# A change to a kernel

A Trainium2 kernel in Tile for eight cores. Each change is traced through the code before it is run; then its result is given, and at the end why.

## The inputs

From the reference program:

~~~python
kernel_name = 'mk_prb_d1_jaxref_r2_63489b'
~~~

The reference program's inputs, by name, type and shape, before any split over the cores:

~~~text
L0_attn_x: bfloat16 [8, 1024, 512]
L0_attn_W_in: bfloat16 [512, 2048]
L0_attn_conv_w: bfloat16 [1024, 1, 4]
L0_attn_conv_b: bfloat16 [1024]
L0_attn_W_x: bfloat16 [1024, 33]
L0_attn_A_log: bfloat16 [1024, 16]
L0_attn_D_param: bfloat16 [1024]
L0_attn_dt_bias: bfloat16 [1024]
L0_attn_W_out: bfloat16 [1024, 512]
L0_ffn_w_gate: bfloat16 [1408, 512]
L0_ffn_w_up: bfloat16 [1408, 512]
L0_ffn_w_down: bfloat16 [512, 1408]
~~~

## The kernel

This version passes the check below.

~~~python
import numpy as np
import concourse.bass as bass
from concourse import mybir
from concourse.libnrt import (
    PhysicalAddress,
    get_dma_mask_from_physical,
    logical_to_physical_core_id,
)
dt = mybir.dt
BF, F32, I32, U16 = dt.bfloat16, dt.float32, dt.int32, dt.uint16
AF = mybir.ActivationFunctionType
ALU = mybir.AluOpType
AX = mybir.AxisListType
GROUPS = [list(range(8))]
CORES = ("core_a", "core_b", "hbm")
MAGIC = 1.5 * 2.0**22
TIE = 1.0 - 2.0**-21
def input_shard_spec():
    return {
        "L0_attn_x": (CORES, None, None),
        "L0_ffn_w_gate": (CORES, None),
        "L0_ffn_w_up": (CORES, None),
        "L0_ffn_w_down": (CORES, None),
    }
def kernel(tc, ins, outs):
    nc = tc.nc
    out = outs[0]
    T, DM, DI, NS, NI = 1024, 512, 1024, 16, 1408
    KD = DI // 128
    KM = DM // 128
    TT = T // 128
    CH = 512
    CHUNKS = [(0, 512), (512, 256), (768, 256)]
    SG = 4
    JB = 88
    x_d = ins["L0_attn_x"]
    cD = nc.dram_tensor("c_rows", [NS, T], BF)
    zD = nc.dram_tensor("z_rows", [128, KD, T], BF)
    xcD = nc.dram_tensor("xc_rows", [128, KD, T], BF)
    ident_d = nc.inline_tensor(np.eye(128, dtype=np.float32), name="ident_f32")
    v, act, pool_e, pe, sp = nc.vector, nc.scalar, nc.gpsimd, nc.tensor, nc.sync
    with (
        tc.sbuf_pool(name="const", bufs=1) as cp,
        tc.psum_pool(name="ps", bufs=1) as pp,
    ):
        def bank(tag, dtype=F32, shape=None):
            bufs = {"g": 3, "bu": 3, "y": 2}[tag]
            if shape is None:
                shape = [128, 512] if dtype == F32 else [128, 1024]
            return pp.tile(shape, dtype, tag=tag, bufs=bufs, name="ps_" + tag)
        rot = [0]
        def anybank(dtype=F32, shape=None):
            rot[0] += 1
            return bank(["bu", "y", "bu", "y", "bu"][rot[0] % 5], dtype, shape)
        ident = cp.tile([128, 128], BF, name="ident")
        pool_e.dma_start(out=ident[:], in_=ident_d[:])
        alog = cp.tile([128, KD * NS], BF, name="alog")
        Aneg = cp.tile([128, KD * NS], F32, name="Aneg")
        cb_b = cp.tile([128, KD], BF, name="cb_b")
        cbias = cp.tile([128, KD], F32, name="cbias")
        dp_b = cp.tile([128, KD], BF, name="dp_b")
        db_b = cp.tile([128, KD], BF, name="db_b")
        dbias = cp.tile([128, KD], F32, name="dbias")
        cw_b = cp.tile([128, KD, 4], BF, name="cw_b")
        wx = cp.tile([128, KD, 33], BF, name="wx")
        diagD = cp.tile([128, KD, 128], BF, name="diagD")
        state = cp.tile([128, KD * NS], F32, name="state")
        xqT = cp.tile([128, KM, T], BF, name="xqT")
        dtt = cp.tile([128, KD, T], BF, name="dtt")
        uT = cp.tile([128, TT, DI], BF, name="uT")
        uTv = uT[:].rearrange("p t (k q) -> p t k q", k=KD)
        Bt = cp.tile([128, TT, NS], F32, name="Bt")
        mine = cp.tile([128, 2112], BF, name="mine")
        def make_diag_b(c0, n, g):
            d = cp.tile([128, CH // 128, SG, 128], BF, name="dB", bufs=NS // SG)
            for t in range(n // 128):
                for s in range(SG):
                    scal = Bt[:, c0 // 128 + t, g * SG + s : g * SG + s + 1]
                    if c0 == 0:
                        v.tensor_scalar(d[:, t, s, :], ident[:], scal, None, ALU.mult)
                    else:
                        act.activation(d[:, t, s, :], ident[:], AF.Copy, scale=scal)
            return d
        def load_c(c0, n, g):
            b = cp.tile([128, SG, CH], BF, name="cB", bufs=NS // SG)
            sp.dma_start(out=b[:, :, 0:n], in_=cD[g * SG : g * SG + SG, c0 : c0 + n].partition_broadcast(128))
            return b
        with tc.sbuf_pool(name="front", bufs=1) as fp:
            xin = fp.tile([128, TT, DM], BF, name="xin")
            for h in range(2):
                sp.dma_start(
                    out=xin[:, 4 * h : 4 * h + 4, :],
                    in_=x_d[0, 512 * h : 512 * h + 512, :].rearrange("(a p) f -> p a f", p=128),
                )
            win_d = ins["L0_attn_W_in"].rearrange("(k p) n -> p k n", p=128)
            winx = fp.tile([128, KM, DI], BF, name="win")
            act.dma_start(out=winx[:], in_=win_d[:, :, 0:DI])
            sp.dma_start(out=cw_b[:], in_=ins["L0_attn_conv_w"].rearrange("(p k) o c -> p k (o c)", k=KD))
            sp.dma_start(out=cb_b[:], in_=ins["L0_attn_conv_b"].rearrange("(p k) -> p k", k=KD))
            sp.dma_start(out=db_b[:], in_=ins["L0_attn_dt_bias"].rearrange("(p k) -> p k", k=KD))
            sp.dma_start(out=dp_b[:], in_=ins["L0_attn_D_param"].rearrange("(p k) -> p k", k=KD))
            sp.dma_start(out=wx[:], in_=ins["L0_attn_W_x"].rearrange("(p k) s -> p k s", k=KD))
            wgu = fp.tile([88, 4, DM], BF, name="wgu")
            sp.dma_start(out=wgu[:, 0:2, :], in_=ins["L0_ffn_w_gate"].rearrange("(e p) f -> p e f", p=88))
            sp.dma_start(out=wgu[:, 2:4, :], in_=ins["L0_ffn_w_up"].rearrange("(e p) f -> p e f", p=88))
            wd = fp.tile([64, NI], BF, name="wd")
            sp.dma_start(out=wd[:], in_=ins["L0_ffn_w_down"][:, :])
            sp.dma_start(out=alog[:], in_=ins["L0_attn_A_log"].rearrange("(p k) s -> p (k s)", k=KD))
            xnT = fp.tile([128, KM, T], BF, name="xnT")
            stats = fp.tile([128, TT, 6], F32, name="stats")
            mv = fp.tile([128, TT, 2], F32, name="mv")
            rstd = fp.tile([128, TT], F32, name="rstd")
            nmr = fp.tile([128, TT], F32, name="nmr")
            xq_scale = fp.tile([128, TT, 32], F32, name="xq_scale")
            xq_rinv = fp.tile([128, TT, 32], F32, name="xq_rinv")
            eps = fp.tile([128, 1], F32, name="eps")
            v.memset(eps[:], 1e-5)
            for h in range(2):
                hs = slice(4 * h, 4 * h + 4)
                for t in range(4 * h, 4 * h + 4):
                    v.bn_stats(stats[:, t, :], xin[:, t, :])
                    v.bn_aggr(mv[:, t, :], stats[:, t, :])
                act.activation(rstd[:, hs], mv[:, hs, 1], AF.Sqrt, bias=eps[:])
                v.reciprocal(rstd[:, hs], rstd[:, hs])
                v.scalar_tensor_tensor(nmr[:, hs], mv[:, hs, 0], -1.0, rstd[:, hs], ALU.mult, ALU.mult)
                for t in range(4 * h, 4 * h + 4):
                    xnb = fp.tile([128, DM], BF, name="xnb", bufs=2)
                    act.activation(xnb[:], xin[:, t, :], AF.Identity, scale=rstd[:, t : t + 1], bias=nmr[:, t : t + 1])
                    tp = bank("g", BF, [128, KM, 128])
                    for k in range(KM):
                        pe.transpose(tp[:, k, :], xnb[:, 128 * k : 128 * k + 128], ident[:])
                    v.tensor_copy(xnT[:, :, 128 * t : 128 * t + 128], tp[:])
            v.tensor_copy(cbias[:], cb_b[:])
            v.tensor_copy(dbias[:], db_b[:])
            wxr = fp.tile([128, KD, 128], BF, name="wxr")
            v.tensor_copy(wxr[:], wx[:, :, 32:33].to_broadcast([128, KD, 128]))
            xc = fp.tile([128, KD, T], BF, name="xc")
            wxv = winx[:].rearrange("p m (q k) -> p m k q", k=KD)
            for k in range(KD):
                cwd = fp.tile([128, 4, 128], BF, name="cwd", bufs=2)
                pool_e.tensor_tensor(
                    cwd[:],
                    ident[:].unsqueeze(1).to_broadcast([128, 4, 128]),
                    cw_b[:, k].unsqueeze(2).to_broadcast([128, 4, 128]),
                    ALU.mult,
                )
                xbp = fp.tile([128, T + 4], BF, name="xbp", bufs=3)
                v.memset(xbp[:, 0:4], 0.0)
                for c in range(2):
                    ps = anybank()
                    for m in range(KM):
                        pe.matmul(ps[:], wxv[:, m, k, :], xnT[:, m, 512 * c : 512 * c + 512], start=(m == 0), stop=(m == KM - 1))
                    (act.copy if c else v.tensor_copy)(xbp[:, 4 + c * 512 : 516 + c * 512], ps[:])
                    ps2 = anybank()
                    for j in range(4):
                        pe.matmul(ps2[:], cwd[:, j, :], xbp[:, 1 + j + c * 512 : 513 + j + c * 512], start=(j == 0), stop=(j == 3))
                    act.activation(xc[:, k, 512 * c : 512 * c + 512], ps2[:], AF.Silu, bias=cbias[:, k : k + 1])
            def quant32(src, dst, nb, P, e_eng, tg, nbuf):
                s3 = src.rearrange("p (b j) -> p b j", j=16)
                t3 = lambda a: a.rearrange("p (b j) -> p b j", j=16)
                scale = fp.tile([128, 32], F32, name=tg + "q_s", bufs=2)[0:P, 0:nb]
                rinv = fp.tile([128, 32], F32, name=tg + "q_r", bufs=2)[0:P, 0:nb]
                va = fp.tile([128, 512], F32, name=tg + "q_v", bufs=nbuf)[0:P, 0 : nb * 16]
                ma = fp.tile([128, 512], F32, name=tg + "q_m", bufs=nbuf)[0:P, 0 : nb * 16]
                v.tensor_reduce(scale, s3, axis=AX.X, op=ALU.max, apply_absolute_value=True)
                v.tensor_scalar(scale, scale, 1.0 / 6.0, 1e-12, ALU.mult, ALU.max)
                v.reciprocal(rinv, scale)
                v.tensor_scalar(rinv, rinv, TIE, None, ALU.mult)
                e_eng.tensor_tensor(t3(va), s3, rinv.unsqueeze(2).to_broadcast([P, nb, 16]), ALU.mult)
                v.tensor_scalar(ma.bitcast(I32), va.bitcast(I32), 0x7F800000, None, ALU.bitwise_and)
                v.tensor_scalar(ma, ma, 1.0, MAGIC, ALU.max, ALU.mult)
                e_eng.tensor_tensor(va, va, ma, ALU.add)
                e_eng.tensor_tensor(va, va, ma, ALU.subtract)
                e_eng.tensor_tensor(dst, t3(va), scale.unsqueeze(2).to_broadcast([P, nb, 16]), ALU.mult)
            mgu = mine[:, 0:1408].rearrange("p (k m j b) -> p k m j b", k=KM, m=2, j=16)
            for m in range(2):
                wq = []
                for e in range(2):
                    wgq = fp.tile([88, DM], BF, name="wgq", bufs=2)
                    quant32(wgu[:, 2 * m + e, :], wgq[:].rearrange("p (b j) -> p b j", j=16), 32, 88, v, "w", 1)
                    wq.append(wgq)
                tp = bank("g", BF, [128, KM, 2, 88])
                for k in range(KM):
                    for e in range(2):
                        pe.transpose(tp[:, k, e, :], wq[e][:, 128 * k : 128 * k + 128], ident[0:88, 0:88])
                for k in range(KM):
                    v.tensor_copy(
                        mgu[:, k, m].rearrange("p j b -> p b j"),
                        tp[:, k].rearrange("p e q -> p (e q)").rearrange("p (b j) -> p b j", j=16),
                    )
            wdq = fp.tile([64, 16, JB], BF, name="wdq")
            for b0 in range(0, JB, 32):
                nb = min(32, JB - b0)
                quant32(wd[:, 16 * b0 : 16 * (b0 + nb)], wdq[:, :, b0 : b0 + nb].rearrange("p j b -> p b j"), nb, 64, v, "w", 1)
            wdqf = wdq[:].rearrange("p j b -> p (j b)")
            tp = bank("g", BF, [128, 11, 64])
            for q in range(11):
                pe.transpose(tp[:, q, :], wdqf[:, 128 * q : 128 * q + 128], ident[0:64, 0:64])
            v.tensor_copy(mine[:, 1408:2112].rearrange("p (q n) -> p q n", n=64), tp[:])
            for t in range(TT):
                xnf = fp.tile([128, DM], F32, name="xnf", bufs=2)
                act.activation(xnf[:], xin[:, t, :], AF.Identity, scale=rstd[:, t : t + 1], bias=nmr[:, t : t + 1])
                xq = fp.tile([128, DM], BF, name="xq", bufs=2)
                quant32(xnf[:], xq[:].rearrange("p (b j) -> p b j", j=16), 32, 128, pool_e, "x", 2)
                tp = bank("g", BF, [128, KM, 128])
                for k in range(KM):
                    pe.transpose(tp[:, k, :], xq[:, 128 * k : 128 * k + 128], ident[:])
                act.copy(xqT[:, :, 128 * t : 128 * t + 128], tp[:])
            for c in range(2):
                cs = slice(c * 512, c * 512 + 512)
                ps = anybank()
                for k in range(KD):
                    pe.matmul(ps[:], wxr[:, k, :], xc[:, k, cs], start=(k == 0), stop=(k == KD - 1))
                for k in range(KD):
                    act.activation(dtt[:, k, cs], ps[:], AF.Softplus, bias=dbias[:, k : k + 1])
                for t in range(c * 4, c * 4 + 4):
                    psb = anybank()
                    for k in range(KD):
                        pe.matmul(psb[:, 0:NS], xc[:, k, 128 * t : 128 * t + 128], wx[:, k, 0:NS], start=(k == 0), stop=(k == KD - 1))
                    v.tensor_copy(Bt[:, t, :], psb[:, 0:NS])
                psc = anybank()
                for k in range(KD):
                    pe.matmul(psc[0:NS, :], wx[:, k, NS : 2 * NS], xc[:, k, cs], start=(k == 0), stop=(k == KD - 1))
                crow = fp.tile([NS, 512], BF, name="crow", bufs=2)
                v.tensor_copy(crow[:], psc[0:NS, :])
                sp.dma_start(out=cD[:, cs], in_=crow[:])
                for k in range(KD):
                    u = fp.tile([128, 512], BF, name="u", bufs=2)
                    v.tensor_tensor(u[:], dtt[:, k, cs], xc[:, k, cs], ALU.mult)
                    tp = anybank(BF, [128, 4, 128])
                    for t in range(4):
                        pe.transpose(tp[:, t, :], u[:, 128 * t : 128 * t + 128], ident[:])
                    (act.copy if k % 2 else v.tensor_copy)(uTv[:, c * 4 : c * 4 + 4, k, :], tp[:])
                if c == 0:
                    act.activation(Aneg[:], alog[:], AF.Exp)
                    v.tensor_scalar(Aneg[:], Aneg[:], -1.0, None, ALU.mult)
                    dB0 = [make_diag_b(0, CHUNKS[0][1], g) for g in range(NS // SG)]
            sp.dma_start(out=xcD[:, :, :], in_=xc[:])
            pool_e.tensor_tensor(
                diagD[:],
                ident[:].unsqueeze(1).to_broadcast([128, KD, 128]),
                dp_b[:].unsqueeze(2).to_broadcast([128, KD, 128]),
                ALU.mult,
            )
            winz = fp.tile([128, KM, DI], BF, name="win")
            sp.dma_start(out=winz[:], in_=win_d[:, :, DI:])
            wzv = winz[:].rearrange("p m (q k) -> p m k q", k=KD)
            for c in range(2):
                cs = slice(c * 512, c * 512 + 512)
                for h in range(2):
                    zt = fp.tile([128, 4, 512], BF, name="zraw", bufs=1)
                    for k in range(4 * h, 4 * h + 4):
                        ps = bank("y")
                        for m in range(KM):
                            pe.matmul(ps[:], wzv[:, m, k, :], xnT[:, m, cs], start=(m == 0), stop=(m == KM - 1))
                        act.copy(zt[:, k - 4 * h, :], ps[:])
                    act.activation(zt[:], zt[:], AF.Silu)
                    sp.dma_start(out=zD[:, 4 * h : 4 * h + 4, cs], in_=zt[:])
        with tc.sbuf_pool(name="main", bufs=1, reuse_waits="tile") as mp:
            every = mp.tile([128, 8, 2112], BF, name="every", tag="big")
            wout = mp.tile([128, KD, DM], BF, name="wout")
            sp.dma_start(out=wout[:], in_=ins["L0_attn_W_out"].rearrange("(p k) n -> p k n", k=KD))
            with tc.collective(replica_groups=GROUPS, shared_outs=[every[:]], sems=1) as cc:
                cc.remote_dma_broadcast_einops(every[:], mine[:], remote_sem=cc.sems[0], repeat="R p f -> S p R f")
                cc.wait_inc(cc.sems[0], 16, acquire=[every[:]])
            ev_gu = every[:, :, 0:1408].rearrange("p r (k m j b) -> p k m j r b", k=KM, m=2, j=16)
            ev_d = every[:, :, 1408:2112].rearrange("p r (q n) -> p q r n", n=64)
            ffnx = mp.tile([128, TT, DM], F32, name="ffnx")
            def ffn_a(t):
                ts_ = slice(128 * t, 128 * t + 128)
                hg = mp.tile([128, NI], BF, name="hg", bufs=1)
                hu = mp.tile([128, NI], BF, name="hu", bufs=1)
                for jg in range(4):
                    for m, dst in ((0, hg), (1, hu)):
                        ps = bank("g")
                        for k in range(KM):
                            pe.matmul(ps[:, 0:352], xqT[:, k, ts_], ev_gu[:, k, m, 4 * jg : 4 * jg + 4], start=(k == 0), stop=(k == KM - 1))
                        act.copy(dst[:, 352 * jg : 352 * jg + 352], ps[:, 0:352])
                act.activation(hg[:], hg[:], AF.Silu)
                hb = mp.tile([128, NI], BF, name="hb", bufs=1)
                v.tensor_tensor(hb[:], hg[:], hu[:], ALU.mult)
                return hb
            def ffn_b(t, hb):
                m1 = mp.tile([128, 704], BF, name="m1", bufs=1)
                m2 = mp.tile([128, 352], BF, name="m2", bufs=1)
                ha = mp.tile([128, NI], BF, name="hm", bufs=1)
                v.tensor_scalar(ha[:].bitcast(U16), hb[:].bitcast(U16), 0x7FFF, None, ALU.bitwise_and)
                v.tensor_tensor(m1[:], ha[:, 0:704], ha[:, 704:], ALU.max)
                v.tensor_tensor(m2[:], m1[:, 0:352], m1[:, 352:], ALU.max)
                v.tensor_tensor(m1[:, 0:176], m2[:, 0:176], m2[:, 176:], ALU.max)
                v.tensor_tensor(m2[:, 0:88], m1[:, 0:88], m1[:, 88:176], ALU.max)
                sc = mp.tile([128, 2, JB], F32, name="sc", bufs=2)
                scb = mp.tile([128, 2, JB], BF, name="scb", bufs=2)
                v.tensor_scalar(sc[:, 0], m2[:, 0:88], 1.0 / 6.0, 1e-12, ALU.mult, ALU.max)
                v.reciprocal(sc[:, 1], sc[:, 0])
                v.tensor_copy(scb[:], sc[:])
                j3 = lambda a: a.rearrange("p (j b) -> p j b", b=JB)
                hv = mp.tile([128, NI], BF, name="hv", bufs=1)
                hm = mp.tile([128, NI], BF, name="hm", bufs=1)
                v.tensor_tensor(j3(hv[:]), j3(hb[:]), scb[:, 1].unsqueeze(1).to_broadcast([128, 16, JB]), ALU.mult)
                v.tensor_scalar(hm[:].bitcast(U16), hv[:].bitcast(U16), 0x7F80, None, ALU.bitwise_and)
                v.tensor_scalar(hm[:], hm[:], 1.0, 96.0, ALU.max, ALU.mult)
                pool_e.tensor_tensor(hv[:], hv[:], hm[:], ALU.add)
                pool_e.tensor_tensor(hv[:], hv[:], hm[:], ALU.subtract)
                v.tensor_tensor(j3(hv[:]), j3(hv[:]), scb[:, 0].unsqueeze(1).to_broadcast([128, 16, JB]), ALU.mult)
                hT = mp.tile([128, 11, 128], BF, name="hT", bufs=1)
                for q0, q1 in ((0, 6), (6, 11)):
                    tp = bank("g", BF, [128, 6, 128])
                    for q in range(q0, q1):
                        pe.transpose(tp[:, q - q0, :], hv[:, 128 * q : 128 * q + 128], ident[:])
                    act.copy(hT[:, q0:q1, :], tp[:, 0 : q1 - q0, :])
                xr = mp.tile([128, DM], BF, name="xr", bufs=2)
                sp.dma_start(out=xr[:], in_=x_d[0, 128 * t : 128 * t + 128, :])
                po = bank("g")
                for q in range(11):
                    pe.matmul(po[:], hT[:, q, :], ev_d[:, q], start=(q == 0), stop=False)
                pe.matmul(po[:], ident[:], xr[:], start=False, stop=True)
                act.copy(ffnx[:, t, :], po[:])
            hbs = {}
            for ci, (c0, n) in enumerate(CHUNKS):
                cs = slice(c0, c0 + n)
                nt, T0 = n // 128, c0 // 128
                last = ci == len(CHUNKS) - 1
                dB = dB0 if ci == 0 else [make_diag_b(c0, n, g) for g in range(NS // SG)]
                cB = [load_c(c0, n, g) for g in range(NS // SG)]
                yg = mp.tile([128, KD, CH], BF, name="yg", bufs=1)
                for k in range(KD):
                    zt = cp.tile([128, CH], BF, name="ztl", bufs=2)
                    sp.dma_start(out=zt[:, 0:n], in_=zD[:, k, cs])
                    xt = cp.tile([128, CH], BF, name="xtl", bufs=2)
                    sp.dma_start(out=xt[:, 0:n], in_=xcD[:, k, cs])
                    yp = bank("y")
                    pe.matmul(yp[:, 0:n], diagD[:, k, :], xt[:, 0:n], start=True, stop=False)
                    for g in range(NS // SG):
                        hh = cp.tile([128, SG, CH], BF, name="hh", bufs=4)
                        for si in range(SG):
                            s = g * SG + si
                            col = k * NS + s
                            dA = cp.tile([128, CH], BF, name="dA", bufs=6)
                            act.activation(dA[:, 0:n], dtt[:, k, cs], AF.Exp, scale=Aneg[:, col : col + 1])
                            bu = bank("bu")
                            for t in range(nt):
                                pe.matmul(bu[:, 128 * t : 128 * t + 128], uTv[:, T0 + t, k, :], dB[g][:, t, si, :], start=True, stop=True)
                            v.tensor_tensor_scan(
                                hh[:, si, 0:n], dA[:, 0:n], bu[:, 0:n],
                                0.0 if ci == 0 else state[:, col : col + 1], ALU.mult, ALU.add,
                            )
                        if not last:
                            act.copy(state[:, k * NS + g * SG : k * NS + g * SG + SG], hh[:, :, n - 1])
                        pool_e.tensor_tensor(hh[:, :, 0:n], hh[:, :, 0:n], cB[g][:, :, 0:n], ALU.mult)
                        for si in range(SG):
                            pe.matmul(yp[:, 0:n], ident[:], hh[:, si, 0:n], start=False, stop=(g == NS // SG - 1 and si == SG - 1))
                    v.tensor_tensor(yg[:, k, 0:n], yp[:, 0:n], zt[:, 0:n], ALU.mult)
                    if ci == 0:
                        ffn_b(k, ffn_a(k))
                ob = mp.tile([128, CH // 128, DM], BF, name="ob", bufs=1)
                for t in range(nt):
                    po = bank("g")
                    for k in range(KD):
                        pe.matmul(po[:], yg[:, k, 128 * t : 128 * t + 128], wout[:, k, :], start=(k == 0), stop=(k == KD - 1))
                    v.tensor_tensor(ob[:, t, :], po[:], ffnx[:, T0 + t, :], ALU.add)
                gath = mp.tile([128, 8, CH // 128, DM], BF, name="gath", tag="big")
                with tc.collective(replica_groups=GROUPS, shared_outs=[gath[:]], sems=1, stream=f"out{ci}") as cc:
                    for arm in tc.SwitchCoreId([mybir.EngineType.Pool], n=128):
                        r = arm.logical % 8
                        root = logical_to_physical_core_id(arm.logical - r, arm.node_id_4)
                        rpa = PhysicalAddress.from_phys(root, node_id=arm.node_id_4)
                        if r:
                            cc.remote_dma(
                                gath[:, r, 0:nt], ob[:, 0:nt], remote_sem=cc.sems[0], pid=rpa.pnc, routing_id=rpa.rid,
                                dma_engine_mask=get_dma_mask_from_physical(int(arm) % 128, root),
                            )
                        else:
                            cc.wait_entry_barrier(synchronizes=[gath[:]])
                            m = 0
                            for q in range(1, 8):
                                qp = logical_to_physical_core_id(arm.logical + q, arm.node_id_4)
                                m += bin(get_dma_mask_from_physical(qp, root)).count("1")
                            cc.wait_inc(cc.sems[0], m, acquire=[gath[:]])
                pid = nc.sync.partition_id()
                o_v = out[:, cs, :].rearrange("r (t p) f -> r p t f", p=128)
                sp.dma_start(out=o_v[0], in_=ob[:, 0:nt])
                for r in range(1, 8):
                    sp.dma_start(out=o_v[r], in_=gath[:, r, 0:nt], cond=(pid < 1))
~~~

## The check

Each version is built for the chip and then run in the instruction-level simulator with its race detector on. The run must end, and the outputs must be finite and agree with the reference within bounds. A version can fail by a data race, a semaphore race, a deadlock, NaN or inf, wrong values, a read of memory that it has not written, or a refusal by the build. The simulator fills memory that was never written with NaN and refuses most reads of bytes that still belong to an earlier tile. Tile gives a tile its slot at its first write; tiles of one tag take their slots in the order in which the code first writes them, while other ready work may be reordered; a deadlock over slots is found when the kernel is built.

## Change 1, to the kernel above

~~~diff
--- before.py
+++ after.py
@@ -1,3 +1,4 @@
+import bisect
 import numpy as np
 import concourse.bass as bass
 from concourse import mybir
@@ -206,56 +207,59 @@
                 for k in range(KM):
                     pe.transpose(tp[:, k, :], xq[:, 128 * k : 128 * k + 128], ident[:])
                 act.copy(xqT[:, :, 128 * t : 128 * t + 128], tp[:])
+            ps_dt = []
             for c in range(2):
                 cs = slice(c * 512, c * 512 + 512)
-                ps = anybank()
+                ps = bank("y")
+                ps_dt.append(ps)
                 for k in range(KD):
                     pe.matmul(ps[:], wxr[:, k, :], xc[:, k, cs], start=(k == 0), stop=(k == KD - 1))
-                for k in range(KD):
-                    act.activation(dtt[:, k, cs], ps[:], AF.Softplus, bias=dbias[:, k : k + 1])
-                for t in range(c * 4, c * 4 + 4):
-                    psb = anybank()
+                psb = bank("bu")
+                for t in range(4):
                     for k in range(KD):
-                        pe.matmul(psb[:, 0:NS], xc[:, k, 128 * t : 128 * t + 128], wx[:, k, 0:NS], start=(k == 0), stop=(k == KD - 1))
-                    v.tensor_copy(Bt[:, t, :], psb[:, 0:NS])
-                psc = anybank()
+                        pe.matmul(psb[:, NS * t : NS * t + NS], xc[:, k, 512 * c + 128 * t : 512 * c + 128 * t + 128], wx[:, k, 0:NS], start=(k == 0), stop=(k == KD - 1))
+                v.tensor_copy(Bt[:, 4 * c : 4 * c + 4, :], psb[:, 0 : 4 * NS].rearrange("p (t s) -> p t s", s=NS))
+                psc = bank("bu")
                 for k in range(KD):
                     pe.matmul(psc[0:NS, :], wx[:, k, NS : 2 * NS], xc[:, k, cs], start=(k == 0), stop=(k == KD - 1))
                 crow = fp.tile([NS, 512], BF, name="crow", bufs=2)
                 v.tensor_copy(crow[:], psc[0:NS, :])
                 sp.dma_start(out=cD[:, cs], in_=crow[:])
+                if c == 0:
+                    dB0 = [make_diag_b(0, CHUNKS[0][1], g) for g in range(NS // SG)]
+            sp.dma_start(out=xcD[:, :, :], in_=xc[:])
+            winz = fp.tile([128, KM, DI], BF, name="win")
+            sp.dma_start(out=winz[:], in_=win_d[:, :, DI:])
+            wzv = winz[:].rearrange("p m (q k) -> p m k q", k=KD)
+            for c in range(2):
+                cs = slice(c * 512, c * 512 + 512)
+                for h in range(2):
+                    zt = fp.tile([128, 4, 512], BF, name="zs", bufs=2)
+                    for k in range(4 * h, 4 * h + 4):
+                        ps = bank("bu")
+                        for m in range(KM):
+                            pe.matmul(ps[:], wzv[:, m, k, :], xnT[:, m, cs], start=(m == 0), stop=(m == KM - 1))
+                        act.activation(zt[:, k - 4 * h, :], ps[:], AF.Silu)
+                    sp.dma_start(out=zD[:, 4 * h : 4 * h + 4, cs], in_=zt[:])
+            for c in range(2):
+                cs = slice(c * 512, c * 512 + 512)
+                for k in range(KD):
+                    act.activation(dtt[:, k, cs], ps_dt[c][:], AF.Softplus, bias=dbias[:, k : k + 1])
                 for k in range(KD):
                     u = fp.tile([128, 512], BF, name="u", bufs=2)
                     v.tensor_tensor(u[:], dtt[:, k, cs], xc[:, k, cs], ALU.mult)
-                    tp = anybank(BF, [128, 4, 128])
+                    tp = bank("bu", BF, [128, 4, 128])
                     for t in range(4):
                         pe.transpose(tp[:, t, :], u[:, 128 * t : 128 * t + 128], ident[:])
-                    (act.copy if k % 2 else v.tensor_copy)(uTv[:, c * 4 : c * 4 + 4, k, :], tp[:])
-                if c == 0:
-                    act.activation(Aneg[:], alog[:], AF.Exp)
-                    v.tensor_scalar(Aneg[:], Aneg[:], -1.0, None, ALU.mult)
-                    dB0 = [make_diag_b(0, CHUNKS[0][1], g) for g in range(NS // SG)]
-            sp.dma_start(out=xcD[:, :, :], in_=xc[:])
+                    v.tensor_copy(uTv[:, c * 4 : c * 4 + 4, k, :], tp[:])
+            act.activation(Aneg[:], alog[:], AF.Exp)
+            v.tensor_scalar(Aneg[:], Aneg[:], -1.0, None, ALU.mult)
             pool_e.tensor_tensor(
                 diagD[:],
                 ident[:].unsqueeze(1).to_broadcast([128, KD, 128]),
                 dp_b[:].unsqueeze(2).to_broadcast([128, KD, 128]),
                 ALU.mult,
             )
-            winz = fp.tile([128, KM, DI], BF, name="win")
-            sp.dma_start(out=winz[:], in_=win_d[:, :, DI:])
-            wzv = winz[:].rearrange("p m (q k) -> p m k q", k=KD)
-            for c in range(2):
-                cs = slice(c * 512, c * 512 + 512)
-                for h in range(2):
-                    zt = fp.tile([128, 4, 512], BF, name="zraw", bufs=1)
-                    for k in range(4 * h, 4 * h + 4):
-                        ps = bank("y")
-                        for m in range(KM):
-                            pe.matmul(ps[:], wzv[:, m, k, :], xnT[:, m, cs], start=(m == 0), stop=(m == KM - 1))
-                        act.copy(zt[:, k - 4 * h, :], ps[:])
-                    act.activation(zt[:], zt[:], AF.Silu)
-                    sp.dma_start(out=zD[:, 4 * h : 4 * h + 4, cs], in_=zt[:])
         with tc.sbuf_pool(name="main", bufs=1, reuse_waits="tile") as mp:
             every = mp.tile([128, 8, 2112], BF, name="every", tag="big")
             wout = mp.tile([128, KD, DM], BF, name="wout")
@@ -266,99 +270,170 @@
             ev_gu = every[:, :, 0:1408].rearrange("p r (k m j b) -> p k m j r b", k=KM, m=2, j=16)
             ev_d = every[:, :, 1408:2112].rearrange("p r (q n) -> p q r n", n=64)
             ffnx = mp.tile([128, TT, DM], F32, name="ffnx")
-            def ffn_a(t):
-                ts_ = slice(128 * t, 128 * t + 128)
-                hg = mp.tile([128, NI], BF, name="hg", bufs=1)
-                hu = mp.tile([128, NI], BF, name="hu", bufs=1)
-                for jg in range(4):
-                    for m, dst in ((0, hg), (1, hu)):
-                        ps = bank("g")
-                        for k in range(KM):
-                            pe.matmul(ps[:, 0:352], xqT[:, k, ts_], ev_gu[:, k, m, 4 * jg : 4 * jg + 4], start=(k == 0), stop=(k == KM - 1))
-                        act.copy(dst[:, 352 * jg : 352 * jg + 352], ps[:, 0:352])
-                act.activation(hg[:], hg[:], AF.Silu)
-                hb = mp.tile([128, NI], BF, name="hb", bufs=1)
-                v.tensor_tensor(hb[:], hg[:], hu[:], ALU.mult)
-                return hb
-            def ffn_b(t, hb):
-                m1 = mp.tile([128, 704], BF, name="m1", bufs=1)
+            NG = NS // SG
+            slots = [(ci, k, g, si) for ci in range(len(CHUNKS)) for k in range(KD) for g in range(NG) for si in range(SG)]
+            PER = KD * NS
+            SLOT_US = {512: 1.5, 256: 0.62, 128: 0.34}
+            stime = [0.0]
+            for ci, _, _, _ in slots:
+                stime.append(stime[-1] + SLOT_US[CHUNKS[ci][1]])
+            events = {}
+            def at(slot, fn):
+                events.setdefault(max(slot, 0), []).append(fn)
+            def at_us(t, fn):
+                at(min(bisect.bisect_left(stime, t), len(slots) + 40), fn)
+            dBs = {(0, g): dB0[g] for g in range(NG)}
+            cBs, dAs, bus, hhs, yps, xts, zts, ygs, obs = {}, {}, {}, {}, {}, {}, {}, {}, {}
+            ffn_t = {}
+            def ctx(ci):
+                c0, n = CHUNKS[ci]
+                return c0, n, slice(c0, c0 + n), n // 128, c0 // 128
+            def do_exp(j):
+                ci, k, g, si = slots[j]
+                c0, n, cs, nt, T0 = ctx(ci)
+                col = k * NS + g * SG + si
+                dA = cp.tile([128, CH], BF, name="dA", bufs=8)
+                act.activation(dA[:, 0:n], dtt[:, k, cs], AF.Exp, scale=Aneg[:, col : col + 1])
+                dAs[j] = dA
+            def do_bu(j):
+                ci, k, g, si = slots[j]
+                c0, n, cs, nt, T0 = ctx(ci)
+                bu = bank("bu")
+                for t in range(nt):
+                    pe.matmul(bu[:, 128 * t : 128 * t + 128], uTv[:, T0 + t, k, :], dBs[ci, g][:, t, si, :], start=True, stop=True)
+                bus[j] = bu
+            def do_scan(j):
+                ci, k, g, si = slots[j]
+                c0, n, cs, nt, T0 = ctx(ci)
+                col = k * NS + g * SG + si
+                if si == 0:
+                    hhs[j // SG] = cp.tile([128, SG, CH], BF, name="hh", bufs=4)
+                v.tensor_tensor_scan(
+                    hhs[j // SG][:, si, 0:n], dAs.pop(j)[:, 0:n], bus.pop(j)[:, 0:n],
+                    0.0 if ci == 0 else state[:, col : col + 1], ALU.mult, ALU.add,
+                )
+            def do_hc(G):
+                ci, k, g, _ = slots[G * SG]
+                c0, n, cs, nt, T0 = ctx(ci)
+                hh = hhs[G]
+                if ci + 1 < len(CHUNKS):
+                    pool_e.tensor_copy(state[:, k * NS + g * SG : k * NS + g * SG + SG], hh[:, :, n - 1])
+                final = G >= len(slots) // SG - 2
+                (v if final else pool_e).tensor_tensor(hh[:, :, 0:n], hh[:, :, 0:n], cBs[ci, g][:, :, 0:n], ALU.mult)
+            def do_yacc(G, si):
+                ci, k, g, _ = slots[G * SG]
+                c0, n, cs, nt, T0 = ctx(ci)
+                if g == 0 and si == 0:
+                    yps[ci, k] = bank("y")
+                    pe.matmul(yps[ci, k][:, 0:n], diagD[:, k, :], xts.pop((ci, k))[:, 0:n], start=True, stop=False)
+                pe.matmul(yps[ci, k][:, 0:n], ident[:], hhs[G][:, si, 0:n], start=False, stop=(g == NG - 1 and si == SG - 1))
+                if si == SG - 1:
+                    hhs.pop(G)
+            def do_yg(ci, k):
+                c0, n, cs, nt, T0 = ctx(ci)
+                if k == 0:
+                    ygs[ci] = mp.tile([128, KD, CH], BF, name="yg", bufs=1)
+                v.tensor_tensor(ygs[ci][:, k, 0:n], yps.pop((ci, k))[:, 0:n], zts.pop((ci, k))[:, 0:n], ALU.mult)
+            def do_loads(ci, k):
+                c0, n, cs, nt, T0 = ctx(ci)
+                zts[ci, k] = cp.tile([128, CH], BF, name="ztl", bufs=2)
+                sp.dma_start(out=zts[ci, k][:, 0:n], in_=zD[:, k, cs])
+                xts[ci, k] = cp.tile([128, CH], BF, name="xtl", bufs=2)
+                sp.dma_start(out=xts[ci, k][:, 0:n], in_=xcD[:, k, cs])
+            def ffn_mm(t, u):
+                jg, m = u // 2, u % 2
+                if u == 0:
+                    ffn_t[t] = {
+                        "h0": mp.tile([128, NI], BF, name="hg", bufs=2),
+                        "h1": mp.tile([128, NI], BF, name="hu", bufs=2),
+                    }
+                ps = bank("g")
+                for k in range(KM):
+                    pe.matmul(ps[:, 0:352], xqT[:, k, 128 * t : 128 * t + 128], ev_gu[:, k, m, 4 * jg : 4 * jg + 4], start=(k == 0), stop=(k == KM - 1))
+                ffn_t[t]["ps", u] = ps
+            def ffn_ev(t, u):
+                jg, m = u // 2, u % 2
+                act.copy(ffn_t[t][f"h{m}"][:, 352 * jg : 352 * jg + 352], ffn_t[t].pop(("ps", u))[:, 0:352])
+            def ffn_silu(t):
+                act.activation(ffn_t[t]["h0"][:], ffn_t[t]["h0"][:], AF.Silu)
+            def ffn_q1(t):
+                d = ffn_t[t]
+                hb = d["hb"] = mp.tile([128, NI], BF, name="hb", bufs=1)
+                v.tensor_tensor(hb[:], d["h0"][:], d["h1"][:], ALU.mult)
+            def ffn_q2(t):
+                d = ffn_t[t]
+                ha = d["ha"] = mp.tile([128, NI], BF, name="hm", bufs=1)
+                m1 = d["m1"] = mp.tile([128, 704], BF, name="m1", bufs=1)
+                v.tensor_scalar(ha[:].bitcast(U16), d["hb"][:].bitcast(U16), 0x7FFF, None, ALU.bitwise_and)
+                v.tensor_tensor(m1[:], ha[:, 0:704], ha[:, 704:], ALU.max)
+            def ffn_q3(t):
+                d = ffn_t[t]
+                m1 = d["m1"]
                 m2 = mp.tile([128, 352], BF, name="m2", bufs=1)
-                ha = mp.tile([128, NI], BF, name="hm", bufs=1)
-                v.tensor_scalar(ha[:].bitcast(U16), hb[:].bitcast(U16), 0x7FFF, None, ALU.bitwise_and)
-                v.tensor_tensor(m1[:], ha[:, 0:704], ha[:, 704:], ALU.max)
                 v.tensor_tensor(m2[:], m1[:, 0:352], m1[:, 352:], ALU.max)
                 v.tensor_tensor(m1[:, 0:176], m2[:, 0:176], m2[:, 176:], ALU.max)
                 v.tensor_tensor(m2[:, 0:88], m1[:, 0:88], m1[:, 88:176], ALU.max)
-                sc = mp.tile([128, 2, JB], F32, name="sc", bufs=2)
-                scb = mp.tile([128, 2, JB], BF, name="scb", bufs=2)
+                sc = d["sc"] = mp.tile([128, 2, JB], F32, name="sc", bufs=1)
                 v.tensor_scalar(sc[:, 0], m2[:, 0:88], 1.0 / 6.0, 1e-12, ALU.mult, ALU.max)
-                v.reciprocal(sc[:, 1], sc[:, 0])
-                v.tensor_copy(scb[:], sc[:])
-                j3 = lambda a: a.rearrange("p (j b) -> p j b", b=JB)
-                hv = mp.tile([128, NI], BF, name="hv", bufs=1)
-                hm = mp.tile([128, NI], BF, name="hm", bufs=1)
-                v.tensor_tensor(j3(hv[:]), j3(hb[:]), scb[:, 1].unsqueeze(1).to_broadcast([128, 16, JB]), ALU.mult)
-                v.tensor_scalar(hm[:].bitcast(U16), hv[:].bitcast(U16), 0x7F80, None, ALU.bitwise_and)
+            def ffn_q4(t):
+                d = ffn_t[t]
+                scb = d["scb"] = mp.tile([128, 2, JB], BF, name="scb", bufs=2)
+                v.reciprocal(d["sc"][:, 1], d["sc"][:, 0])
+                v.tensor_copy(scb[:], d["sc"][:])
+            j3 = lambda a: a.rearrange("p (j b) -> p j b", b=JB)
+            def ffn_q5(t):
+                d = ffn_t[t]
+                hv = d["hv"] = mp.tile([128, NI], BF, name="hv", bufs=2)
+                v.tensor_tensor(j3(hv[:]), j3(d["hb"][:]), d["scb"][:, 1].unsqueeze(1).to_broadcast([128, 16, JB]), ALU.mult)
+            def ffn_q6(t):
+                d = ffn_t[t]
+                hm = d["hm"] = mp.tile([128, NI], BF, name="hm", bufs=1)
+                v.tensor_scalar(hm[:].bitcast(U16), d["hv"][:].bitcast(U16), 0x7F80, None, ALU.bitwise_and)
                 v.tensor_scalar(hm[:], hm[:], 1.0, 96.0, ALU.max, ALU.mult)
-                pool_e.tensor_tensor(hv[:], hv[:], hm[:], ALU.add)
-                pool_e.tensor_tensor(hv[:], hv[:], hm[:], ALU.subtract)
-                v.tensor_tensor(j3(hv[:]), j3(hv[:]), scb[:, 0].unsqueeze(1).to_broadcast([128, 16, JB]), ALU.mult)
-                hT = mp.tile([128, 11, 128], BF, name="hT", bufs=1)
-                for q0, q1 in ((0, 6), (6, 11)):
-                    tp = bank("g", BF, [128, 6, 128])
-                    for q in range(q0, q1):
-                        pe.transpose(tp[:, q - q0, :], hv[:, 128 * q : 128 * q + 128], ident[:])
-                    act.copy(hT[:, q0:q1, :], tp[:, 0 : q1 - q0, :])
-                xr = mp.tile([128, DM], BF, name="xr", bufs=2)
-                sp.dma_start(out=xr[:], in_=x_d[0, 128 * t : 128 * t + 128, :])
-                po = bank("g")
-                for q in range(11):
-                    pe.matmul(po[:], hT[:, q, :], ev_d[:, q], start=(q == 0), stop=False)
-                pe.matmul(po[:], ident[:], xr[:], start=False, stop=True)
-                act.copy(ffnx[:, t, :], po[:])
-            hbs = {}
-            for ci, (c0, n) in enumerate(CHUNKS):
-                cs = slice(c0, c0 + n)
-                nt, T0 = n // 128, c0 // 128
-                last = ci == len(CHUNKS) - 1
-                dB = dB0 if ci == 0 else [make_diag_b(c0, n, g) for g in range(NS // SG)]
-                cB = [load_c(c0, n, g) for g in range(NS // SG)]
-                yg = mp.tile([128, KD, CH], BF, name="yg", bufs=1)
-                for k in range(KD):
-                    zt = cp.tile([128, CH], BF, name="ztl", bufs=2)
-                    sp.dma_start(out=zt[:, 0:n], in_=zD[:, k, cs])
-                    xt = cp.tile([128, CH], BF, name="xtl", bufs=2)
-                    sp.dma_start(out=xt[:, 0:n], in_=xcD[:, k, cs])
-                    yp = bank("y")
-                    pe.matmul(yp[:, 0:n], diagD[:, k, :], xt[:, 0:n], start=True, stop=False)
-                    for g in range(NS // SG):
-                        hh = cp.tile([128, SG, CH], BF, name="hh", bufs=4)
-                        for si in range(SG):
-                            s = g * SG + si
-                            col = k * NS + s
-                            dA = cp.tile([128, CH], BF, name="dA", bufs=6)
-                            act.activation(dA[:, 0:n], dtt[:, k, cs], AF.Exp, scale=Aneg[:, col : col + 1])
-                            bu = bank("bu")
-                            for t in range(nt):
-                                pe.matmul(bu[:, 128 * t : 128 * t + 128], uTv[:, T0 + t, k, :], dB[g][:, t, si, :], start=True, stop=True)
-                            v.tensor_tensor_scan(
-                                hh[:, si, 0:n], dA[:, 0:n], bu[:, 0:n],
-                                0.0 if ci == 0 else state[:, col : col + 1], ALU.mult, ALU.add,
-                            )
-                        if not last:
-                            act.copy(state[:, k * NS + g * SG : k * NS + g * SG + SG], hh[:, :, n - 1])
-                        pool_e.tensor_tensor(hh[:, :, 0:n], hh[:, :, 0:n], cB[g][:, :, 0:n], ALU.mult)
-                        for si in range(SG):
-                            pe.matmul(yp[:, 0:n], ident[:], hh[:, si, 0:n], start=False, stop=(g == NS // SG - 1 and si == SG - 1))
-                    v.tensor_tensor(yg[:, k, 0:n], yp[:, 0:n], zt[:, 0:n], ALU.mult)
-                    if ci == 0:
-                        ffn_b(k, ffn_a(k))
-                ob = mp.tile([128, CH // 128, DM], BF, name="ob", bufs=1)
-                for t in range(nt):
-                    po = bank("g")
-                    for k in range(KD):
-                        pe.matmul(po[:], yg[:, k, 128 * t : 128 * t + 128], wout[:, k, :], start=(k == 0), stop=(k == KD - 1))
-                    v.tensor_tensor(ob[:, t, :], po[:], ffnx[:, T0 + t, :], ALU.add)
+            def ffn_q7(t, op):
+                d = ffn_t[t]
+                pool_e.tensor_tensor(d["hv"][:], d["hv"][:], d["hm"][:], op)
+            def ffn_q8(t):
+                d = ffn_t[t]
+                v.tensor_tensor(j3(d["hv"][:]), j3(d["hv"][:]), d["scb"][:, 0].unsqueeze(1).to_broadcast([128, 16, JB]), ALU.mult)
+            def ffn_tr(t, h):
+                d = ffn_t[t]
+                if h == 0:
+                    d["hT"] = mp.tile([128, 11, 128], BF, name="hT", bufs=1)
+                    d["xr"] = mp.tile([128, DM], BF, name="xr", bufs=1)
+                    sp.dma_start(out=d["xr"][:], in_=x_d[0, 128 * t : 128 * t + 128, :])
+                q0, q1 = ((0, 6), (6, 11))[h]
+                tp = d["tp", h] = bank("g", BF, [128, 6, 128])
+                for q in range(q0, q1):
+                    pe.transpose(tp[:, q - q0, :], d["hv"][:, 128 * q : 128 * q + 128], ident[:])
+            def ffn_trc(t, h):
+                d = ffn_t[t]
+                q0, q1 = ((0, 6), (6, 11))[h]
+                act.copy(d["hT"][:, q0:q1, :], d.pop(("tp", h))[:, 0 : q1 - q0, :])
+            def ffn_dn(t, i):
+                d = ffn_t[t]
+                if i == 0:
+                    d["po"] = bank("g")
+                for q in range(4 * i, min(4 * i + 4, 11)):
+                    pe.matmul(d["po"][:], d["hT"][:, q, :], ev_d[:, q], start=(q == 0), stop=False)
+                if i == 2:
+                    pe.matmul(d["po"][:], ident[:], d["xr"][:], start=False, stop=True)
+            def ffn_out(t):
+                act.copy(ffnx[:, t, :], ffn_t.pop(t)["po"][:])
+            def wo_mm(ci, t, k0, k1):
+                po = obs.get((ci, t))
+                if po is None:
+                    po = obs[ci, t] = bank("g")
+                for k in range(k0, k1):
+                    pe.matmul(po[:], ygs[ci][:, k, 128 * t : 128 * t + 128], wout[:, k, :], start=(k == 0), stop=(k == KD - 1))
+            def wo_add(ci, t):
+                c0, n, cs, nt, T0 = ctx(ci)
+                if t == 0:
+                    obs[ci] = mp.tile([128, CH // 128, DM], BF, name="ob", bufs=1)
+                v.tensor_tensor(obs[ci][:, t, :], obs.pop((ci, t))[:], ffnx[:, T0 + t, :], ALU.add)
+            def deliver(ci):
+                c0, n, cs, nt, T0 = ctx(ci)
+                ob = obs[ci]
                 gath = mp.tile([128, 8, CH // 128, DM], BF, name="gath", tag="big")
                 with tc.collective(replica_groups=GROUPS, shared_outs=[gath[:]], sems=1, stream=f"out{ci}") as cc:
                     for arm in tc.SwitchCoreId([mybir.EngineType.Pool], n=128):
@@ -382,3 +457,77 @@
                 sp.dma_start(out=o_v[0], in_=ob[:, 0:nt])
                 for r in range(1, 8):
                     sp.dma_start(out=o_v[r], in_=gath[:, r, 0:nt], cond=(pid < 1))
+            NSL = len(slots)
+            LEXP, LBU = 6, 2
+            for j, (ci, k, g, si) in enumerate(slots):
+                G = j // SG
+                if si == 0 and g == 0:
+                    at(j - 10, lambda ci=ci, k=k: do_loads(ci, k))
+                if k == 0 and si == 0:
+                    if ci:
+                        def mk(ci=ci, g=g):
+                            c0, n = CHUNKS[ci]
+                            dBs[ci, g] = make_diag_b(c0, n, g)
+                        at(j - 16 + SG - LBU + 1, mk)
+                    at(j - 16 + 8 if ci else 0, lambda ci=ci, g=g: cBs.__setitem__((ci, g), load_c(CHUNKS[ci][0], CHUNKS[ci][1], g)))
+                if si == SG - 1:
+                    at(j + 1, lambda G=G: do_hc(G))
+                    for i in range(SG):
+                        at(j + SG + 2 + i, lambda G=G, i=i: do_yacc(G, i))
+                    if g == NG - 1:
+                        at(j + 2 * SG + 3, lambda ci=ci, k=k: do_yg(ci, k))
+            t0 = 12.0
+            for t in range(TT):
+                b = t0 + 23.5 * t
+                for u in range(8):
+                    at_us(b + 2.9 * u, lambda t=t, u=u: ffn_mm(t, u))
+                    at_us(b + 2.9 * u + 2.5, lambda t=t, u=u: ffn_ev(t, u))
+                at_us(b + 24.5, lambda t=t: ffn_silu(t))
+                for i, f in enumerate((ffn_q1, ffn_q2, ffn_q3, ffn_q4, ffn_q5, ffn_q6)):
+                    at_us(b + 30 + 1.5 * i, lambda t=t, f=f: f(t))
+                at_us(b + 40, lambda t=t: ffn_q7(t, ALU.add))
+                at_us(b + 46, lambda t=t: ffn_q7(t, ALU.subtract))
+                at_us(b + 54, lambda t=t: ffn_q8(t))
+                for h in range(2):
+                    at_us(b + 57 + 1.5 * h, lambda t=t, h=h: ffn_tr(t, h))
+                    at_us(b + 59 + 1.5 * h, lambda t=t, h=h: ffn_trc(t, h))
+                for i in range(3):
+                    at_us(b + 63 + 1.5 * i, lambda t=t, i=i: ffn_dn(t, i))
+                at_us(b + 69, lambda t=t: ffn_out(t))
+            for ci, (c0, n) in enumerate(CHUNKS):
+                nt = n // 128
+                if ci + 1 < len(CHUNKS):
+                    b = stime[(ci + 1) * PER + 3 * SG + 4]
+                    if ci == 0:
+                        b = max(b, t0 + 23.5 * 6 + 69)
+                    for t in range(nt):
+                        for h in range(2):
+                            at_us(b + 4 * t + 2 * h, lambda ci=ci, t=t, h=h: wo_mm(ci, t, 4 * h, 4 * h + 4))
+                        at_us(b + 4 * t + 5, lambda ci=ci, t=t: wo_add(ci, t))
+                    e = b + 4 * nt + 5
+                    if ci == 0:
+                        e = max(e, t0 + 23.5 * 7 + 73)
+                    at_us(e, lambda ci=ci: deliver(ci))
+                else:
+                    for k in range(KD):
+                        jj = ci * PER + 16 * k + 15 + 2 * SG + 4
+                        for t in range(nt):
+                            at(jj, lambda ci=ci, t=t, k=k: wo_mm(ci, t, k, k + 1))
+                    for t in range(nt):
+                        at(NSL + 40 + t, lambda ci=ci, t=t: wo_add(ci, t))
+                    at(NSL + 50, lambda ci=ci: deliver(ci))
+            ET = mybir.EngineType
+            with tc.manual_schedule(engines={ET.PE, ET.Activation, ET.DVE, ET.Pool}):
+                for j in range(LEXP):
+                    do_exp(j)
+                for j in range(LBU):
+                    do_bu(j)
+                for j in range(max(NSL, max(events) + 1)):
+                    if j + LEXP < NSL:
+                        do_exp(j + LEXP)
+                    if j + LBU < NSL:
+                        do_bu(j + LBU)
+                    if j < NSL:
+                        do_scan(j)
+                    for fn in events.pop(j, ()):
+                        fn()
~~~

### Trace

1. The diff, hunk by hunk.
   - `import bisect`.
   - Front: `ps_dt` keeps two "y" banks. B goes into columns `NS * t` of one "bu" bank, with one copy into `Bt`. z uses "bu" banks with Silu straight from PSUM into `zs` (bufs=2). Softplus, u and uT move after z, and `Aneg` moves after those.
   - Main: the chunk loop becomes small functions. Tags touched: dA (8), hg/hu (2), hv (2), sc (1), xr (1), and hb, hm, m1, m2, hT, yg and ob at 1. The PSUM tags stay g 3, bu 3, y 2. `state` copies move to Pool.
   - Tail: an event table `at`/`at_us` places the functions in slots 0 to 383 and beyond. All are issued in `manual_schedule` for PE, Activation, DVE and Pool.

2. Do the four B groups in one bank corrupt each other? Group t runs its eight matmuls k=0..7 to the end before group t+1 starts. The columns are 0-15, 16-31, 32-47 and 48-63. The Trainium skill's PSUM page says a `first_mm` matmul clears bits, not data, over the bank. Finished sums therefore survive, and the columns are disjoint. This closes.

3. Do the held "y" banks starve the front? `ps_dt` holds both "y" banks until Softplus. In between, psb, psc, z and the u transposes all call `bank("bu")`, and no third "y" tile is written before Softplus reads. `dB0` needs only `Bt` and `ident`. `Aneg` is written before the first `do_exp`. This closes.

4. Do bu, dA and hh keep enough slots in program order? Trip j issues exp(j+6), bu(j+2) and scan(j).
   - bu: trip 0 writes bu 2 while 0 and 1 are held, which makes 3. In trip 100, bu 102 takes the slot that scan 99 freed. The rule is that bu(j+2) needs scan(j-1).
   - dA: at most seven are live of 8.
   - hh: group G is first written at slot 4G and last read at 4G+12, while group G+4 starts at 4G+16, so four suffice.
   - All three close.

5. Do the FFN single buffers turn over? Offsets from b, with a period of 23.5:
   - hb is live 30 to 36.
   - hm serves ha at 31.5, then is live 37.5 to 46; the next ha comes at 55.
   - hT is live 57 to 66, and the next is at 80.5.
   - hg is live 0 to 30, and its slot returns at 47.
   - hv is live 36 to 61.5, and its slot returns at 83.
   - These close.

6. Does dB or cB for chunk 1 overtake its readers? `mk` for g runs at slot 115+4g. The last `do_bu` reading dB(0,g) is for slot 115+4g and is issued in trip 113+4g. cB(1,g) loads at 120+4g, after `do_hc` at 116+4g. Both close.

7. Do the g banks run out? The three FFN-tail tiles (tp0, tp1, po) do not pile up with more than one gate/up tile beyond the three banks. Around time 235, wo_mm tiles 2 and 3 and tp0 of t=7 are held when `ffn_tr(7,1)` comes up, just before `wo_add(0,2)` in the same slot 198. PE may have to pause for that add. DVE needs only scan 198, and bu 198 was issued in trip 196, so the pause ends by itself.

8. Does the single `yg` slot turn over? The writer is `ygs[ci] = mp.tile([128, KD, CH], BF, name="yg", bufs=1)`, first written by the multiply in `do_yg(ci, 0)`. The readers are `wo_mm`, through `ygs[ci][:, k, 128 * t : 128 * t + 128]`.
   - Writer for ci=1, k=0: the group's last slot is j = 128 + 15 = 143, and `at(j + 2 * SG + 3, ...)` gives slot 154.
   - Readers for ci=0: `b = stime[(ci + 1) * PER + 3 * SG + 4]` is stime[144] = 192 + 16·0.62 = 201.92. It is then raised by `b = max(b, t0 + 23.5 * 6 + 69)` to 12 + 141 + 69 = 222.
   - The first `wo_mm(0,0)` is at 222: (222-192)/0.62 = 48.4, so slot 128 + 49 = 177. The last, t=3 and h=1, is at 222 + 12 + 2 = 236: 70.97, so slot 199.
   - The new yg tile is thus written in trip 154, while the old tile's reads are issued in trips 177 to 199.

9. Can the engines get past that? `manual_schedule` names both PE and DVE, so each follows the written order.
   - DVE runs scan(154), then meets `do_yg(1, 0)`. It needs the slot of `ygs[0]`, whose release depends on all 32 chunk-0 `wo_mm` matmuls.
   - PE in trip 155 issues bu(157), freed by scan(154). In trip 156, bu(158) needs the bank that scan(155) frees.
   - scan(155) stands behind `do_yg(1, 0)` on DVE. PE is therefore held in trip 156, and `wo_mm(0,0)` stands behind it in trip 177.
   - The cycle is closed: DVE waits for PE's trips 177-199, and PE waits for DVE's trip 155. Even an unraised b of 201.92 would put the last read at 215.92, slot 167, still past 154.

10. Is the chunk 1 to chunk 2 turnover similar? `do_yg(2, 0)` is at slot 256 + 15 + 11 = 282. The last `wo_mm(1,1)` is at 281.28 + 6 = 287.28, also slot 282 and appended later. PE's bu(284) needs scan(281), which is done, so PE reaches the matmul and DVE resumes. That boundary is no fault.

11. Does delivery add another hazard? `gath` shares "big" with `every`. The last `ffn_dn(7, 2)` is at 176.5 + 66 = 242.5, and `deliver(0)` at max(243, 249.5) = 249.5 comes after it. `ob` for chunk 1 is first written after 281, later than `deliver(0)`. Nothing is found there.

12. Weighing: the arithmetic of the front holds, and the other pools turn over. The `yg` cycle depends on no timing, only on the written order and one buffer, so it is met on every schedule. Expected is a slot deadlock, reported when the kernel is built, before any value is computed.

Verdict before the run: it deadlocks (chance of passing: 4 in 100).

### Result

The version deadlocked.

~~~text
concourse.bass_interp.DeadlockException: Deadlock detected!
Tile cB_4661 (needed by I-4662, InstDMACopy from kernel.py::87) is waiting for a slot of tag 'cB' (without tag= or offset=, a tile's tag is its name) of pool 'const' (bufs=4); all of that tag's slots are held by cB_3171, cB_3243, cB_3331, cB_3377.
Tile xr_4004 (needed by I-4005, InstDMACopy from kernel.py::404) is waiting for a slot of tag 'xr' (without tag= or offset=, a tile's tag is its name) of pool 'main' (bufs=1); all of that tag's slots are held by xr_3631.
Tile ztl_3547 (needed by I-3548, InstDMACopy from kernel.py::340) is waiting for a slot of tag 'ztl' (without tag= or offset=, a tile's tag is its name) of pool 'const' (bufs=2); all of that tag's slots are held by ztl_3128, ztl_3402.
Tile xtl_3876 (needed by I-3877, InstDMACopy from kernel.py::342) is waiting for a slot of tag 'xtl' (without tag= or offset=, a tile's tag is its name) of pool 'const' (bufs=2); all of that tag's slots are held by xtl_3549, xtl_3720.
Tile yg_3586 (needed by I-3587, InstTensorTensor from kernel.py::336) is waiting for a slot of tag 'yg' (without tag= or offset=, a tile's tag is its name) of pool 'main' (bufs=1); all of that tag's slots are held by yg_1590.
Tile ps_bu_3602 (needed by I-3603, InstMatmult from kernel.py::303) is waiting for a slot of tag 'bu' of pool 'ps' (bufs=3); all of that tag's slots are held by ps_bu_3572, ps_bu_3582, ps_bu_3595.
Tile dA_3610 (needed by I-3611, InstActivation from kernel.py::296) is waiting for a slot of tag 'dA' (without tag= or offset=, a tile's tag is its name) of pool 'const' (bufs=8); all of that tag's slots are held by dA_3533, dA_3540, dA_3551, dA_3558, dA_3570, dA_3580, dA_3593, dA_3600.
If the tiles on a line above must be live at the same time, raise bufs= for their tag or give some of them another tag.
[cut]
~~~

## Trying a fix

Steps 8 and 9 found it: yg_3586 waits for the only slot, held by yg_1590, whose matmuls follow on PE. Chunk 1's products need other bytes. A second 8192-byte slot overfills SBUF; `mine`, dead after its broadcast, has 2112 columns and chunk 1 needs 2048.

~~~diff
--- before.py
+++ after.py
@@ -333,5 +333,5 @@
                 c0, n, cs, nt, T0 = ctx(ci)
                 if k == 0:
-                    ygs[ci] = mp.tile([128, KD, CH], BF, name="yg", bufs=1)
+                    ygs[ci] = mine[:, 0 : KD * n].rearrange("p (k n) -> p k n", k=KD) if ci == 1 else mp.tile([128, KD, CH], BF, name="yg", bufs=1)
                 v.tensor_tensor(ygs[ci][:, k, 0:n], yps.pop((ci, k))[:, 0:n], zts.pop((ci, k))[:, 0:n], ALU.mult)
             def do_loads(ci, k):
~~~

At slot 154 DVE waits only for the old broadcast's read of `mine`, so scan(155) and the chunk-0 `wo_mm` calls can follow. Chunk 2 takes the yg slot at 282, long after slot 199. No bytes are added to roughly 212016 of about 212800. The risks are that the broadcast's source read is not ordered before the rewrite, or that a fault later in chunk 1 or in the deliveries now shows. The counts after slot 154 close. Chance of passing: 82 in 100.

The patched version passed the check.

The pass shows the cycle gone and the rewrite of `mine` accepted. It does not test that a second yg slot overfills SBUF, and no printed message gives the byte counts. The patched version was not run on a chip. It cures the fault and keeps the schedule; chunk 1 now depends on `mine` being dead. "DVE waits only for the old broadcast's read" is false: that multiply also needs its `yp` matmuls and `zt` load. Moving the chunk-0 reads before slot 154 would also break this cycle; it was not tried.

## Why change 1 failed

A tile gets its slot at its first write, as the check's text says, and Tile releases the slot only after every access to the tile. Inside `manual_schedule` a wait for that release holds everything written behind it on the same engine, if `manual_schedule` names that engine.

The kernel before the change also has one `yg`, but writes each chunk's output matmuls before the next chunk's first `yg` write, outside any manual schedule.

On a chip. The build stops while the instructions are being ordered, so no program exists and nothing reaches a chip.

The trace in hindsight. The forecast was right, and by the true cause. Steps 8 and 9 decided it, and their slots recount correctly. Step 5 has false numbers, without effect on the finding. "hv is live 36 to 61.5": its last read is `ffn_tr` with h=1, at 57 + 1.5 = 58.5. "hT is live 57 to 66, and the next is at 80.5": its first write is in `ffn_trc`, at 59, and the next at 82.5. "hg is live 0 to 30, and its slot returns at 47": first written by `ffn_ev` at 2.5, and again at 49.5. The first run does not reach the pause in step 7 or the places in steps 10 and 11. The patched version keeps the lines of steps 7 and 11, and its pass agrees with both. Step 10 stays untested, since chunk 1 no longer uses the yg slot there. The trace named no second fault, and the patched version showed none.

To carry over. When a loop is turned into a fixed per-engine order with delayed consumers, compare, for each tag of n buffers, the place in the written order of a tile's first write with that of the last access to the tile n tiles earlier. If that access is written later, check whether its engine can reach it while the writer's engine stands still.
